# Attention phase: value projection done for two head groups at a time in two token halves, with a 17-column value/ones operand and a matching PV output layout

A Trainium2 kernel in raw Bass, reviewed for correctness before it was run.

## The reference

~~~python
import numpy as np
import jax
import jax.numpy as jnp
def _softmax(x, axis=-1):
    return jax.nn.softmax(x, axis=axis)
def _gelu(x):
    return jax.nn.gelu(x, approximate=True)
def _silu(x):
    return jax.nn.silu(x)
def _sigmoid(x):
    return jax.nn.sigmoid(x)
def _layernorm(x, axis=-1, eps=1e-05):
    m = jnp.mean(x, axis=axis, keepdims=True)
    v = jnp.var(x, axis=axis, keepdims=True)
    return (x - m) / jnp.sqrt(v + eps)
def _scatter_add(tgt, idx, src, axis=0):
    return tgt.at[idx].add(src)
def _segment_sum(src, seg, n):
    return jax.ops.segment_sum(src, seg, n)
kernel_name = 'mk_seq_postln_d1_jaxref_r4_78abd4'
def setup_inputs(seed: int=0):
    np.random.seed(seed)
    _w = jnp.asarray
    def _L0_attn_setup():
        import jax, jax.numpy as jnp
        import numpy as np
        N_HEAD = 16
        LATENT = 32
        def _rotate_half(x):
            xe = x[..., ::2]
            xo = x[..., 1::2]
            return jnp.stack((-xo, xe), axis=-1).reshape(x.shape)
        def _rope_tables(T, latent_dim, dtype):
            inv_freq = 1.0 / 10000.0 ** (jnp.arange(0, latent_dim, 2, dtype=jnp.float32) / latent_dim)
            t = jnp.arange(T, dtype=jnp.float32)
            freqs = jnp.outer(t, inv_freq)
            cos = jnp.repeat(jnp.cos(freqs), 2, axis=-1)[:, :latent_dim]
            sin = jnp.repeat(jnp.sin(freqs), 2, axis=-1)[:, :latent_dim]
            return (cos.astype(dtype), sin.astype(dtype))
        key = jax.random.key(seed)
        ks = jax.random.split(key, 14)
        C = 256
        hd = C // N_HEAD
        L = LATENT
        s = 0.02
        return {'x': jax.random.normal(ks[0], (4, 512, C), jnp.float32), 'c_attn_w': jax.random.normal(ks[1], (3 * C, C), jnp.float32) * s, 'c_attn_b': jnp.zeros((3 * C,), jnp.float32), 'q2l_w': jax.random.normal(ks[2], (L, hd), jnp.float32) * s, 'q2l_b': jnp.zeros((L,), jnp.float32), 'kv2l_w': jax.random.normal(ks[3], (L, hd), jnp.float32) * s, 'kv2l_b': jnp.zeros((L,), jnp.float32), 'l2o_w': jax.random.normal(ks[4], (hd, L), jnp.float32) * s, 'l2o_b': jnp.zeros((hd,), jnp.float32), 'wqk_w': jax.random.normal(ks[5], (L, L), jnp.float32) * s, 'wqk_b': jnp.zeros((L,), jnp.float32), 'cproj_w': jax.random.normal(ks[6], (C, C), jnp.float32) * s, 'cproj_b': jnp.zeros((C,), jnp.float32)}
    _L0_attn_in = _L0_attn_setup()
    def _L0_ffn_setup():
        import jax, jax.numpy as jnp
        import numpy as np
        DIM = 256
        E = 8
        K = 2
        EPS = 1e-05
        def _ln(x, g, b):
            mu = jnp.mean(x, axis=-1, keepdims=True)
            var = jnp.mean(jnp.square(x - mu), axis=-1, keepdims=True)
            return (x - mu) * jax.lax.rsqrt(var + EPS) * g + b
        key = jax.random.key(seed)
        ks = jax.random.split(key, 8)
        H = 2 * DIM
        s_in = 1.0 / np.sqrt(DIM)
        s_h = 1.0 / np.sqrt(H)
        return {'x': jax.random.normal(ks[0], (2, 512, DIM), dtype=jnp.float32), 'gate_w': jax.random.uniform(ks[1], (DIM, E), minval=-s_in, maxval=s_in, dtype=jnp.float32), 'w1': jax.random.uniform(ks[2], (E, DIM, H), minval=-s_in, maxval=s_in, dtype=jnp.float32), 'b1': jax.random.uniform(ks[3], (E, H), minval=-s_in, maxval=s_in, dtype=jnp.float32), 'ln1_g': jnp.ones((E, H), dtype=jnp.float32), 'ln1_b': jnp.zeros((E, H), dtype=jnp.float32), 'w2': jax.random.uniform(ks[4], (E, H, DIM), minval=-s_h, maxval=s_h, dtype=jnp.float32), 'b2': jax.random.uniform(ks[5], (E, DIM), minval=-s_h, maxval=s_h, dtype=jnp.float32), 'ln_g': jnp.ones((DIM,), dtype=jnp.float32), 'ln_b': jnp.zeros((DIM,), dtype=jnp.float32)}
    _L0_ffn_in = _L0_ffn_setup()
    _d = {'L0_attn_x': _L0_attn_in['x'], 'L0_attn_c_attn_w': _L0_attn_in['c_attn_w'], 'L0_attn_c_attn_b': _L0_attn_in['c_attn_b'], 'L0_attn_q2l_w': _L0_attn_in['q2l_w'], 'L0_attn_q2l_b': _L0_attn_in['q2l_b'], 'L0_attn_kv2l_w': _L0_attn_in['kv2l_w'], 'L0_attn_kv2l_b': _L0_attn_in['kv2l_b'], 'L0_attn_l2o_w': _L0_attn_in['l2o_w'], 'L0_attn_l2o_b': _L0_attn_in['l2o_b'], 'L0_attn_wqk_w': _L0_attn_in['wqk_w'], 'L0_attn_wqk_b': _L0_attn_in['wqk_b'], 'L0_attn_cproj_w': _L0_attn_in['cproj_w'], 'L0_attn_cproj_b': _L0_attn_in['cproj_b'], 'L0_ffn_gate_w': _L0_ffn_in['gate_w'], 'L0_ffn_w1': _L0_ffn_in['w1'], 'L0_ffn_b1': _L0_ffn_in['b1'], 'L0_ffn_ln1_g': _L0_ffn_in['ln1_g'], 'L0_ffn_ln1_b': _L0_ffn_in['ln1_b'], 'L0_ffn_w2': _L0_ffn_in['w2'], 'L0_ffn_b2': _L0_ffn_in['b2'], 'L0_ffn_ln_g': _L0_ffn_in['ln_g'], 'L0_ffn_ln_b': _L0_ffn_in['ln_b']}
    _x0 = _d['L0_attn_x']
    _d['L0_attn_x'] = jax.random.normal(jax.random.fold_in(jax.random.key(seed), 1), (8, 1024, 256), dtype=_x0.dtype)
    del _x0
    return _d
def reference(L0_attn_x, L0_attn_c_attn_w, L0_attn_c_attn_b, L0_attn_q2l_w, L0_attn_q2l_b, L0_attn_kv2l_w, L0_attn_kv2l_b, L0_attn_l2o_w, L0_attn_l2o_b, L0_attn_wqk_w, L0_attn_wqk_b, L0_attn_cproj_w, L0_attn_cproj_b, L0_ffn_gate_w, L0_ffn_w1, L0_ffn_b1, L0_ffn_ln1_g, L0_ffn_ln1_b, L0_ffn_w2, L0_ffn_b2, L0_ffn_ln_g, L0_ffn_ln_b):
    def _L0_attn_ref(x, c_attn_w, c_attn_b, q2l_w, q2l_b, kv2l_w, kv2l_b, l2o_w, l2o_b, wqk_w, wqk_b, cproj_w, cproj_b):
        import jax, jax.numpy as jnp
        import numpy as np
        N_HEAD = 16
        LATENT = 32
        def _rotate_half(x):
            xe = x[..., ::2]
            xo = x[..., 1::2]
            return jnp.stack((-xo, xe), axis=-1).reshape(x.shape)
        def _rope_tables(T, latent_dim, dtype):
            inv_freq = 1.0 / 10000.0 ** (jnp.arange(0, latent_dim, 2, dtype=jnp.float32) / latent_dim)
            t = jnp.arange(T, dtype=jnp.float32)
            freqs = jnp.outer(t, inv_freq)
            cos = jnp.repeat(jnp.cos(freqs), 2, axis=-1)[:, :latent_dim]
            sin = jnp.repeat(jnp.sin(freqs), 2, axis=-1)[:, :latent_dim]
            return (cos.astype(dtype), sin.astype(dtype))
        B, T, C = x.shape
        H = N_HEAD
        hd = C // H
        L = q2l_w.shape[0]
        qkv = x @ c_attn_w.T + c_attn_b
        q, k, v = jnp.split(qkv, 3, axis=2)
        def heads(t):
            return t.reshape(B, T, H, hd).transpose(0, 2, 1, 3)
        q, k, v = (heads(q), heads(k), heads(v))
        q_lat = q @ q2l_w.T + q2l_b
        k_lat = k @ kv2l_w.T + kv2l_b
        v_lat = v @ kv2l_w.T + kv2l_b
        cos, sin = _rope_tables(T, L, x.dtype)
        cos = cos[None, None]
        sin = sin[None, None]
        q_lat = q_lat * cos + _rotate_half(q_lat) * sin
        k_lat = k_lat * cos + _rotate_half(k_lat) * sin
        q_for_k = q_lat @ wqk_w.T + wqk_b
        att = jnp.einsum('bhql,bhkl->bhqk', q_for_k, k_lat) * L ** (-0.5)
        causal = jnp.tril(jnp.ones((T, T), dtype=bool))
        att = jnp.where(causal[None, None], att, -jnp.inf)
        att = jax.nn.softmax(att, axis=-1)
        y_lat = jnp.einsum('bhqk,bhkl->bhql', att, v_lat)
        y = y_lat @ l2o_w.T + l2o_b
        y = y.transpose(0, 2, 1, 3).reshape(B, T, C)
        return y @ cproj_w.T + cproj_b
    def _L0_ffn_ref(x, gate_w, w1, b1, ln1_g, ln1_b, w2, b2, ln_g, ln_b):
        import jax, jax.numpy as jnp
        import numpy as np
        DIM = 256
        E = 8
        K = 2
        EPS = 1e-05
        def _ln(x, g, b):
            mu = jnp.mean(x, axis=-1, keepdims=True)
            var = jnp.mean(jnp.square(x - mu), axis=-1, keepdims=True)
            return (x - mu) * jax.lax.rsqrt(var + EPS) * g + b
        shape = x.shape
        xf = x.reshape(-1, shape[-1])
        gates = jax.nn.softmax(xf @ gate_w, axis=-1)
        topw, topi = jax.lax.top_k(gates, K)
        topw = topw / jnp.sum(topw, axis=-1, keepdims=True)
        combine = jnp.sum(topw[:, :, None] * jax.nn.one_hot(topi, E, dtype=xf.dtype), axis=1)
        h = jnp.einsum('td,edh->teh', xf, w1) + b1
        h = _ln(h, ln1_g, ln1_b)
        h = jax.nn.gelu(h, approximate=False)
        y = jnp.einsum('teh,ehd->ted', h, w2) + b2
        out = jnp.einsum('ted,te->td', y, combine)
        out = _ln(out + xf, ln_g, ln_b)
        return out.reshape(shape)
    x = L0_attn_x
    x = _layernorm(x + _L0_attn_ref(x, L0_attn_c_attn_w, L0_attn_c_attn_b, L0_attn_q2l_w, L0_attn_q2l_b, L0_attn_kv2l_w, L0_attn_kv2l_b, L0_attn_l2o_w, L0_attn_l2o_b, L0_attn_wqk_w, L0_attn_wqk_b, L0_attn_cproj_w, L0_attn_cproj_b), axis=-1)
    x = _layernorm(x + _L0_ffn_ref(x, L0_ffn_gate_w, L0_ffn_w1, L0_ffn_b1, L0_ffn_ln1_g, L0_ffn_ln1_b, L0_ffn_w2, L0_ffn_b2, L0_ffn_ln_g, L0_ffn_ln_b), axis=-1)
    return x
_drawn_inputs = setup_inputs
def setup_inputs(seed=0):
    import zlib
    import numpy as np
    out = dict(_drawn_inputs(seed))
    spreads = {'L0_attn_c_attn_b': (0.0, 0.8),
     'L0_attn_q2l_b': (0.0, 0.8),
     'L0_attn_kv2l_b': (0.0, 0.8),
     'L0_attn_l2o_b': (0.0, 0.1),
     'L0_attn_wqk_b': (0.0, 0.8),
     'L0_attn_cproj_b': (0.0, 0.1),
     'L0_ffn_ln1_g': (1.0, 0.2),
     'L0_ffn_ln1_b': (0.0, 0.569),
     'L0_ffn_ln_g': (1.0, 0.2),
     'L0_ffn_ln_b': (0.0, 0.1)}
    factors = {'L0_attn_c_attn_w': 8.0,
     'L0_attn_q2l_w': 8.0,
     'L0_attn_kv2l_w': 8.0,
     'L0_attn_l2o_w': 7.786,
     'L0_attn_wqk_w': 8.0,
     'L0_ffn_b1': 6.037,
     'L0_ffn_b2': 5.949}
    for name, (base, spread) in spreads.items():
        noise = np.random.default_rng([zlib.crc32(name.encode()), seed]).standard_normal(out[name].shape)
        drawn = base * np.exp(spread * noise) if base else spread * noise
        out[name] = jnp.asarray(drawn.astype(out[name].dtype))
    for name, factor in factors.items():
        out[name] = (out[name] * factor).astype(out[name].dtype)
    return out
~~~

## The kernel before

This version passed the check below.

Parts that the change does not touch are left out, as marked.

~~~python
from contextlib import ExitStack
import numpy as np
import concourse.bass as bass
from concourse import mybir
F32, F32R, BF16 = mybir.dt.float32, mybir.dt.float32r, mybir.dt.bfloat16
I32, U32 = mybir.dt.int32, mybir.dt.uint32
ACT = mybir.ActivationFunctionType
ALU = mybir.AluOpType
AX_X = mybir.AxisListType.X
P = 128
B, T, C = 8, 1024, 256
NH, HD, L = 16, 16, 32
HG = P // L
GROUPS = NH // HG
KC = C // P
TB = T // P
HALF = 512
E, H = 8, 512
FC = H // P
TILES = B * TB
MAX_TILES = 2 * TILES + E
HALF_TILES = MAX_TILES // 2
CG = 4
EXPERT_LOADS = ("w1", "w2", "ln1_g", "ln1_b")
BF16_BITS = ("ident_bf", "mask", "mask_T", "before", "ones")
EPS = 1e-5
NEG = -1e30
STEPS = [(0, (0, 1)), (0, (2, 3)), (1, (0, 1)), (1, (2, 3)), (1, (4, 5)), (1, (6, 7))]
S_FIRST, S_LAST = 3, 23
SLOTS = 3
N_TILES = (11, 1)
C_FIRST = (2, 7)
A_FIRST = 10
def weight_phase(nc, dram, wts, consts):
    with ExitStack() as ctx:
        sb = lambda name, shape, dt=F32: ctx.enter_context(nc.sbuf_tensor(name, shape, dt))
        sem = lambda name: ctx.enter_context(nc.semaphore(name))
        wn = sb("wn", [P, 6, C])
        bd_lat = sb("bd_lat", [P, 2, 2 * P])
        kv_bd = sb("kv_bd", [P, 2, P])
        lo_bd = sb("lo_bd", [P, 2, P])
        b_cols = sb("b_cols", [P, 6])
        lat_b = sb("lat_b", [P, 2])
        bv_rep = sb("bv_rep", [P, 2, P])
        kvb_rep = sb("kvb_rep", [P, 2, P])
# ... lines 46 to 49 left out
        lat_ps = [ctx.enter_context(nc.psum_tensor(f"lat_ps{i}", [P, HALF], F32)) for i in range(4)]
        vo_ps = [ctx.enter_context(nc.psum_tensor(f"vo_ps{i}", [P, HALF], F32)) for i in range(2)]
        m_ps = ctx.enter_context(nc.psum_tensor("m_ps", [P, HALF], F32))
        b_ps = ctx.enter_context(nc.psum_tensor("b_ps", [P, HALF], F32))
# ... lines 54 to 94 left out
        def _(dve):
# ... lines 96 to 100 left out
            for kc in range(KC):
                for side in range(2):
                    nc.vector.tensor_copy(wts["lat_hi"][:, kc, side, :], lat_ps[2 * kc + side][:]).then_inc(hi_ready, 1)
                nc.vector.tensor_copy(wts["vo_hi"][:, kc, :], vo_ps[kc][:, 0:C]).then_inc(hi_ready, 1)
            dve.wait_ge(hi_ready, 3 * KC)
            for kc in range(KC):
                for side in range(2):
                    nc.vector.tensor_tensor(wts["lat_lo"][:, kc, side, :], lat_ps[2 * kc + side][:],
                                            wts["lat_hi"][:, kc, side, :].bitcast(F32), ALU.subtract)
                nc.vector.tensor_tensor(wts["vo_lo"][:, kc, :], vo_ps[kc][:, 0:C],
                                        wts["vo_hi"][:, kc, :].bitcast(F32), ALU.subtract)
            for side in range(2):
                nc.vector.tensor_scalar(wts["lat_bias"][:, side, :], b_ps[:, GROUPS * side:GROUPS * side + GROUPS],
                                        lat_b[:, side:side + 1], None, ALU.add)
            nc.vector.memset(wts["eps"][:], EPS)
            nc.vector.tensor_tensor(wts["vo_bias"][:], b_ps[:, 2 * P:4 * P], lo_b[:], ALU.add).then_inc(split, 1)
            dve.wait_ge(split, 1)
def attention_phase(nc, dram, wts, consts, x1_dram, logits_dram, inv_dram):
    with ExitStack() as ctx:
        sb = lambda name, shape, dt=F32: ctx.enter_context(nc.sbuf_tensor(name, shape, dt))
        sem = lambda name: ctx.enter_context(nc.semaphore(name))
        x_raw = sb("x_raw", [P, T])
        x_hi = sb("x_hi", [P, KC, T], F32R)
        x_lo = sb("x_lo", [P, KC, T], F32R)
        u = [sb(f"u{s}", [P, T]) for s in range(2)]
        u_rot = sb("u_rot", [P, T])
        hi = [sb(f"qk_hi{s}", [P, T], F32R) for s in range(2)]
        q_stack = sb("q_stack", [3 * L + 2, 2, HG, T], F32R)
        k_stack = sb("k_stack", [3 * L + 2, 2, HG, T], F32R)
        v_ones = sb("v_ones", [P, 2, TB, HG, 2 * HD])
        probs = sb("probs", [P, 2, HG, 2 * HALF])
        neg_max_a = sb("neg_max_a", [P, HG * TB])
        neg_max_b = sb("neg_max_b", [P, HG * TB])
        neg_max = sb("neg_max", [P, HG * TB])
        max_hi = sb("max_hi", [HG * TB, P], F32R)
        max_lo = sb("max_lo", [HG * TB, P], F32R)
        sums = sb("sums", [P, HALF // L])
        minus_one = sb("minus_one", [P, HALF // L])
        inv_rep = sb("inv_rep", [P, HALF])
        y_T = sb("y_T", [P, GROUPS, T])
        z = sb("z", [P, TB, C])
        z_stats = sb("z_stats", [P, TB, 6])
# ... lines 143 to 147 left out
        ring = [ctx.enter_context(nc.psum_tensor(f"ring{i}", [P, HALF], F32)) for i in range(SLOTS)]
        sc = [ctx.enter_context(nc.psum_tensor(f"scores_T{i}", [P, 2 * HALF], F32)) for i in range(2)]
        o_ps = ctx.enter_context(nc.psum_tensor("o_ps", [P, HALF], F32))
# ... lines 151 to 160 left out
        stacked = [sem(f"stacked{h}") for h in range(HG)]
        v_ready = sem("v_ready")
        max_taken, neg_max_ready = sem("max_taken"), sem("neg_max_ready")
        z_T_ready, logits_ready, logits_stored = sem("z_T_ready"), sem("logits_ready"), sem("logits_stored")
# ... lines 165 to 169 left out
        sums_loaded, inv_ready, inv_stored = sem("sums_loaded"), sem("inv_ready"), sem("inv_stored")
        inv_loaded, y_ready, exponent_set = sem("inv_loaded"), sem("y_ready"), sem("exponent_set")
        z_ready, stats_ready, mv_ready = sem("z_ready"), sem("stats_ready"), sem("mv_ready")
        std_ready, rstd_ready, x1_ready, x1_stored = (sem("std_ready"), sem("rstd_ready"), sem("x1_ready"),
                                                      sem("x1_stored"))
        def step_blocks(s):
            c, pair = STEPS[s]
            return c, [(kb, max(HALF * c, P * kb), HALF * (c + 1) - max(HALF * c, P * kb)) for kb in pair]
        def stage_a():
            return [("U", 0, 0), ("U", 0, 1), ("U", 1, 0), ("U", 1, 1)]
        def stage_s():
            return [("S", h, qb, part) for h in range(HG) for qb in range(TB) for part in range(1 + qb // 4)]
        def unit_items(scores, project, batch_in, batch_out, start=False):
            items, s_items = [], stage_s() if scores else []
            extra = {i: [] for i in range(24)}
            if project:
                for i, it in enumerate(stage_a()):
                    extra[A_FIRST + i].append(it)
            if batch_out:
                for tb in range(TB):
                    extra[C_FIRST[tb // 4] + tb % 4].append(("C", tb))
                extra[17].append(("NORM_Z",))
                for pair in range(TB // 2):
                    extra[18 + pair].append(("ZT", pair))
                    extra[19 + pair].append(("G", pair))
            if not start:
                extra[N_TILES[1]].append(("N", 1))
            extra[N_TILES[0]].append(("N", 0))
            for i, it in enumerate(s_items):
                extra[S_FIRST + i * (S_LAST - S_FIRST) // len(s_items)].append(it)
            if scores:
                extra[0].append(("V",))
                extra[22].append(("MT",))
            if project:
                extra[23] += [("WQ", 0), ("WQ", 1), ("ROPE_K",)]
            if batch_in:
                extra[0].append(("X", 0))
                extra[A_FIRST - 1].append(("X", 1))
            for s in range(6):
                for h in range(HG):
                    items.append(("B", s, h))
                    if h == 1 and s:
                        items.append(("PV", s - 1))
                    items += extra[HG * s + h]
            return items + [("PV", 5)]
        RING = {"V", "U", "WQ", "S", "MT", "C", "ZT", "G"}
        uses = lambda items: sum(it[0] in RING for it in items)
        PROLOGUE = ([("X", 0), ("X", 1)] + stage_a() + [("WQ", 0), ("WQ", 1), ("ROPE_K",)],
                    stage_a() + [("WQ", 0), ("WQ", 1), ("ROPE_K",)], [("V",)] + stage_s() + [("MT",)])
        def program(emit, loop):
            r = 0
            for items, g in zip(PROLOGUE, (2, 3, 3)):
                emit(items, -1, g, (r, 0, 0))
                r += uses(items)
            head = unit_items(True, True, False, False, start=True)
            emit(head, 0, 0, (r, 0, 0))
            r += uses(head)
            body = [(unit_items(True, True, g == 2, g == 0), g) for g in (1, 2, 3, 0)]
            per = sum(uses(items) for items, _ in body)
            assert per % SLOTS == 0
            with loop(0, B - 1, 1) as b:
                at = r
                for items, g in body:
                    emit(items, b + 1 if g == 0 else b, g, (at, per, b))
                    at += uses(items)
            r += per * (B - 1)
            for g in (1, 2, 3):
                tail = unit_items(g < 3, g < 2, False, False)
                emit(tail, B - 1, g, (r, 0, 0))
                r += uses(tail)
            emit([("C", tb) for tb in range(4)] + [("N", 1)] + [("C", tb) for tb in range(4, TB)] + [("NORM_Z",)]
                 + [(kind, pair) for pair in range(TB // 2) for kind in ("ZT", "G")], B, 0, (r, 0, 0))
        def use(first, k):
            at, per, b = first
            return at + k + (per * b if per else 0), (at + k) % SLOTS
        def wait_apart(eng, signal, value):
            value = value if isinstance(value, int) else eng.to_reg(value)
            eng.wait_ge(begun, 1)
            eng.wait_ge(signal, value)
        def before(b):
            return isinstance(b, int) and b < 0
        def first_group(b, g):
            return before(b) and g == 2
        def first_unit(b, g):
            return isinstance(b, int) and b == 0 and g == 0
        block = ctx.enter_context(nc.Block())
        @block.sync
        def _(sp):
# ... lines 258 to 261 left out
            def load_residual(b):
                sp.dma_start(z[:], dram["x"][b].rearrange("(tb p) c -> p tb c", p=P)).then_inc(res_loaded, 16)
            def swap_rows(m):
                for s in range(2):
# ... lines 266 to 270 left out
            def stack(m, par, first, heads=range(HG)):
# ... lines 272 to 275 left out
                for h in heads:
                    rows = slice(L * h, L * h + L)
                    for stk, i, src in ((q_stack, 0, hi[0]), (q_stack, 1, hi[0]), (q_stack, 2, u[0]),
                                        (k_stack, 0, hi[1]), (k_stack, 1, u[1]), (k_stack, 2, hi[1])):
                        sp.dma_start(stk[L * i:L * i + L, par, h, :].bitcast(F32),
                                     src[rows, :].bitcast(F32)).then_inc(stacked[h], 16)
            def max_rows(m, par):
                wait(max_lo_ready, m + 1)
                for row, src in ((3 * L, max_hi), (3 * L + 1, max_lo)):
                    sp.dma_start(q_stack[row:row + 1, par, :, :].bitcast(F32), src[:].bitcast(F32)).then_inc(max_row, 16)
            def store(b):
                wait(x1_ready, TB * b + TB)
                sp.dma_start(x1_dram[b].rearrange("(tb p) c -> p tb c", p=P), z[:]).then_inc(x1_stored, 16)
            def store_logits(b):
                wait(logits_ready, TB // 2 * (b + 1))
                sp.dma_start(logits_dram[b].rearrange("tb p e -> p tb e"), logits[:]).then_inc(logits_stored, 16)
            load_x(0, 0)
            load_residual(0)
# ... lines 294 to 318 left out
            for g in (1, 2, 3):
                n = 4 * (B - 1) + g
                if g < 3:
                    stack(n + 1, (g + 1) % 2, False)
                if g < 2:
                    swap_rows(n + 2)
                if g < 3:
                    max_rows(n + 1, (g + 1) % 2)
            store(B - 1)
            store_logits(B - 1)
            wait(x1_stored, 16 * B)
            wait(logits_stored, 16 * B)
        @block.tensor
        def _(pe):
            recent = []
            def read_by(it, n, b):
                kind = it[0]
                if kind == "V":
                    return v_ready, n + 2
                if kind == "U":
                    return u_ready[it[1]], 2 * (n + 2) + it[2] + 1
                if kind == "WQ":
                    return q_lo_ready, 2 * (n + 2) + it[1] + 1
                if kind == "S":
                    return max_taken, 48 * (n + 1) + stage_s().index(it) + 1
                if kind == "MT":
                    return max_lo_ready, n + 2
                signal = {"C": z_ready, "ZT": z_T_ready, "G": logits_ready}[kind]
                each = TB if kind == "C" else TB // 2
                return signal, each * (b - 1) + it[1] + 1
            def emit(items, b, g, first):
                n = 4 * b + g
                k = 0
                if first[1] and g == 1:
                    recent[:] = [read_by(it, n - 1, b) for it in (("MT",), ("WQ", 0), ("WQ", 1))]
                for it in items:
                    kind = it[0]
# ... lines 356 to 362 left out
                    if kind == "B":
                        s, h = it[1:]
                        t = 24 * n + HG * s + h
                        if s == 0 and h == 0:
                            pe.wait_ge(max_row, 32 * n + 32)
                            if first_unit(b, g):
                                pe.wait_ge(ones_set, 1)
                        if not (first_unit(b, g) and HG * s + h < 2):
                            pe.wait_ge(exp_done, t - 1)
                        c, blocks = step_blocks(s)
                        dst = sc[(HG * s + h) % 2]
                        for j, (kb, q0, w) in enumerate(blocks):
                            cols = slice(HALF - w, HALF) if j == 0 else slice(HALF, HALF + w)
                            diag = P * kb >= HALF * c
                            last = nc.tensor.matmul(dst[:, cols], k_stack[:, g % 2, h, P * kb:P * kb + P],
                                                    q_stack[:, g % 2, h, q0:q0 + w], start=True, stop=not diag)
                            if diag:
                                last = nc.tensor.matmul(dst[:, cols.start:cols.start + P], consts["ident_bf"][:],
                                                        consts["mask_T"][:], start=False, stop=True)
                        last.then_inc(sc_full, 1)
                    elif kind == "PV":
                        s = it[1]
                        c, blocks = step_blocks(s)
                        pe.wait_ge(exp_done, 24 * n + HG * s + HG)
                        if s == 0:
                            pe.wait_ge(v_ready, n + 1)
                        if s == 2 or s == 0 and not first_unit(b, g):
                            pe.wait_ge(o_read, 2 * n + c)
                        for j, (kb, q0, w) in enumerate(blocks):
                            cols = slice(HALF - w, HALF) if j == 0 else slice(HALF, HALF + w)
                            for h in range(HG):
                                last = nc.tensor.matmul(o_ps[32 * h:32 * h + 32, q0 - HALF * c:HALF],
                                                        v_ones[:, g % 2, kb, h, :], probs[:, s % 2, h, cols],
                                                        start=kb == 0, stop=kb == 4 * c + 3)
                        last.then_inc(pv_done, 1)
                    elif kind == "V":
                        gm = (g + 1) % 4
                        for tb in range(TB):
                            t = slice(P * tb, P * tb + P)
                            terms = [(a, w_, kc) for kc in range(KC) for a, w_ in
                                     ((x_hi, wts["vo_hi"]), (x_hi, wts["vo_lo"]), (x_lo, wts["vo_hi"]))]
                            for i, (a, w_, kc) in enumerate(terms):
                                last = nc.tensor.matmul(out[:, 64 * tb:64 * tb + 64], a[:, kc, t],
                                                        w_[:, kc, 64 * gm:64 * gm + 64], start=i == 0, stop=i == 5)
                        last.then_inc(ring_full, 1)
                    elif kind == "U":
                        side, half = it[1:]
                        gm = (g + 2) % 4
                        if gm == 0 and side == 0 and half == 0:
                            pe.wait_ge(x_lo_ready, 2 * b + 4)
                        cols = slice(HALF * half, HALF * half + HALF)
                        m_cols = slice(P * gm, P * gm + P)
                        terms = [(w_, a, kc) for kc in range(KC) for w_, a in
                                 ((wts["lat_hi"], x_hi), (wts["lat_hi"], x_lo), (wts["lat_lo"], x_hi))]
                        for i, (w_, a, kc) in enumerate(terms):
                            last = nc.tensor.matmul(out[:], w_[:, kc, side, m_cols], a[:, kc, cols],
                                                    start=i == 0, stop=i == 5)
                        last.then_inc(ring_full, 1)
                    elif kind == "WQ":
                        half = it[1]
                        if half == 0:
                            pe.wait_ge(rope_done[0], n + 3)
                        nc.tensor.matmul(out[:], wts["wqk"][:], u[0][:, HALF * half:HALF * half + HALF],
                                         start=True, stop=True).then_inc(ring_full, 1)
                    elif kind == "S":
                        h, qb, part = it[1:]
# ... lines 429 to 442 left out
                    elif kind == "C":
                        tb = it[1]
                        if tb % 4 == 0:
                            pe.wait_ge(y_ready, 8 * b - (tb == 0))
                        for gy in range(GROUPS):
                            last = nc.tensor.matmul(out[:, 0:C], y_T[:, gy, P * tb:P * tb + P], wts["cproj"][:, gy, :],
# ... lines 449 to 467 left out
        def _(act):
            def emit(items, b, g, first):
# ... lines 470 to 472 left out
                for it in items:
# ... lines 474 to 487 left out
                    elif kind == "U":
# ... lines 489 to 493 left out
                        nc.scalar.activation(u[side][:, HALF * half:HALF * half + HALF], src[:], ACT.Identity,
                                             bias=wts["lat_bias"][:, side, gm:gm + 1]).then_inc(u_ready[side], 1)
                    elif kind == "ROPE_K":
                        act.wait_ge(rope_done[1], n + 3)
                        nc.scalar.activation(hi[1][:], u[1][:], ACT.Identity).then_inc(k_hi_ready, 1)
                    elif kind == "WQ":
                        cols = slice(HALF * it[1], HALF * it[1] + HALF)
                        act.wait_ge(ring_full, number + 1)
                        nc.scalar.activation(hi[0][:, cols], src[:], ACT.Identity,
                                             bias=wts["q_bias"][:, 0:1]).then_inc(q_hi_ready, 1)
                    elif kind == "MT":
                        act.wait_ge(ring_full, number + 1)
                        if not before(b):
                            act.wait_ge(max_row, 32 * (n + 1))
                        nc.scalar.activation(max_hi[:], src[0:HG * TB, 0:P], ACT.Identity).then_inc(max_hi_ready, 1)
                    elif kind == "N":
                        c = it[1]
# ... lines 511 to 517 left out
                    elif kind == "NORM_Z":
                        act.wait_ge(mv_ready, TB * b)
                        nc.scalar.activation(z_std[:], z_mv[:, :, 1], ACT.Sqrt,
                                             bias=wts["eps"][:, 0:1]).then_inc(std_ready, 1)
            program(emit, act.Fori)
        @block.vector
        def _(dve):
            def emit(items, b, g, first):
# ... lines 526 to 528 left out
                for it in items:
                    kind = it[0]
                    if kind in RING:
                        number, slot = use(first, k)
                        k += 1
                        src = ring[slot]
                        if kind != "U":
                            if kind == "MT":
                                dve.wait_ge(max_taken, 48 * (n + 2))
                                nc.vector.tensor_tensor(neg_max[:], neg_max_a[:], neg_max_b[:],
                                                        ALU.min).then_inc(neg_max_ready, 1)
                            dve.wait_ge(ring_full, number + 1)
                    if kind == "X":
                        kc = it[1]
                        dve.wait_ge(x_loaded, 16 * (2 * b + kc + 3))
                        nc.vector.tensor_copy(x_hi[:, kc, :], x_raw[:]).then_inc(x_hi_ready, 1)
                        dve.wait_ge(x_hi_ready, 2 * b + kc + 3)
                        nc.vector.tensor_tensor(x_lo[:, kc, :], x_raw[:], x_hi[:, kc, :].bitcast(F32),
                                                ALU.subtract).then_inc(x_lo_ready, 1)
                    elif kind == "V":
                        gv = (g + 1) % 4
                        bias = wts["vo_bias"][:, 64 * gv:64 * gv + 64].rearrange("p (h d) -> p h d", h=HG)
                        nc.vector.tensor_tensor(v_ones[:, gv % 2, :, :, 0:HD],
                                                src[:].rearrange("p (t h d) -> p t h d", t=TB, h=HG),
                                                bias.unsqueeze(1).to_broadcast([P, TB, HG, HD]),
                                                ALU.add).then_inc(v_ready, 1)
                    elif kind == "ROPE_K":
                        dve.wait_ge(k_hi_ready, n + 3)
                        nc.vector.tensor_tensor(u[1][:].bitcast(F32R), u[1][:], hi[1][:].bitcast(F32),
                                                ALU.subtract).then_inc(k_lo_ready, 1)
                    elif kind == "WQ":
                        cols = slice(HALF * it[1], HALF * it[1] + HALF)
                        dve.wait_ge(q_hi_ready, 2 * (n + 2) + it[1] + 1)
                        nc.vector.scalar_tensor_tensor(out=u[0][:, cols].bitcast(F32R), in0=src[:], scalar=wts["q_bias"][:, 0:1],
                                                       in1=hi[0][:, cols].bitcast(F32), op0=ALU.add,
                                                       op1=ALU.subtract).then_inc(q_lo_ready, 1)
                    elif kind == "S":
                        h, qb, part = it[1:]
                        w = min(HALF * part + HALF, P * (qb + 1)) - HALF * part
                        dst = (neg_max_a, neg_max_b)[part]
                        nc.vector.tensor_reduce(dst[:, TB * h + qb:TB * h + qb + 1], src[:, 0:w], AX_X, ALU.max,
                                                negate=True).then_inc(max_taken, 1)
                    elif kind == "MT":
                        dve.wait_ge(max_hi_ready, n + 2)
                        nc.vector.tensor_tensor(max_lo[:], src[0:HG * TB, 0:P], max_hi[:].bitcast(F32),
                                                ALU.subtract).then_inc(max_lo_ready, 1)
                    elif kind == "C":
                        tb = it[1]
                        done = TB * (b - 1) + tb + 1
                        if tb == 0:
                            dve.wait_ge(res_loaded, 16 * b)
                        nc.vector.tensor_tensor(z[:, tb, :], src[:, 0:C], z[:, tb, :], ALU.add).then_inc(z_ready, 1)
                        dve.wait_ge(z_ready, done)
                        nc.vector.bn_stats(z_stats[:, tb, :], z[:, tb, :]).then_inc(stats_ready, 1)
                        wait_apart(dve, stats_ready, done)
                        nc.vector.bn_aggr(z_mv[:, tb, :], z_stats[:, tb, :]).then_inc(mv_ready, 1)
                    elif kind == "ZT":
                        pair = it[1] % 2
                        nc.vector.tensor_copy(z_T[:, 2 * pair:2 * pair + 2, :],
                                              src[:].rearrange("p (t c) -> p t c", t=2)).then_inc(z_T_ready, 1)
                    elif kind == "G":
                        nc.vector.tensor_copy(logits[:, 2 * it[1]:2 * it[1] + 2, :],
                                              src[:, 0:2 * E].rearrange("p (t e) -> p t e", t=2)).then_inc(logits_ready, 1)
                    elif kind == "NORM_Z":
                        dve.wait_ge(std_ready, b)
                        nc.vector.reciprocal(z_rstd[:], z_std[:]).then_inc(rstd_ready, 1)
                        dve.wait_ge(rstd_ready, b)
                        for tb in range(TB):
                            nc.vector.tensor_scalar(z[:, tb, :], z[:, tb, :], z_mv[:, tb, 0:1], z_rstd[:, tb:tb + 1],
                                                    ALU.subtract, ALU.mult).then_inc(x1_ready, 1)
            nc.vector.memset(v_ones[:], 1.0)
            nc.vector.memset(neg_max_b[:], -NEG).then_inc(begun, 1)
            program(emit, dve.Fori)
        @block.gpsimd
        def _(pool):
            def rotate(m, s):
                pool.wait_ge(rot_loaded[s], 32 * m + 32)
                nc.gpsimd.tensor_tensor(u[s][:], u[s][:], consts["cos"][:], ALU.mult).then_inc(cos_done[s], 1)
                nc.gpsimd.tensor_tensor(u_rot[:], u_rot[:], consts["sin"][:], ALU.mult).then_inc(sin_done[s], 1)
                pool.wait_ge(cos_done[s], m + 1)
                pool.wait_ge(sin_done[s], m + 1)
                nc.gpsimd.tensor_tensor(u[s][:], u[s][:], u_rot[:], ALU.add).then_inc(rope_done[s], 1)
            nc.gpsimd.memset(k_stack[3 * L:3 * L + 2, :, :, :].bitcast(F32), 1.0).then_inc(ones_set, 1)
            pool.wait_ge(ones_set, 1)
            nc.gpsimd.memset(minus_one[:], -1.0).then_inc(exponent_set, 1)
            pool.wait_ge(exponent_set, 1)
            def divide(m, gy, c):
                done = 2 * m + c + 1
                cols = slice(HALF * c, HALF * c + HALF)
                wait_apart(pool, o_read, done)
                pool.dma_start(sums[:], y_T[HD:P:L, gy, cols]).then_inc(sums_loaded, 16)
                pool.wait_ge(sums_loaded, 16 * done)
                nc.gpsimd.tensor_tensor(sums[:], sums[:], minus_one[:], ALU.pow).then_inc(inv_ready, 1)
# ... lines 622 to 624 left out
                pool.dma_start(inv_rep[:], inv_dram.rearrange("(h a) t -> h (a t)", h=HG).unsqueeze(1)
                               .to_broadcast([HG, L, HALF])).then_inc(inv_loaded, 16)
                pool.wait_ge(inv_loaded, 16 * done)
                nc.gpsimd.tensor_tensor(y_T[:, gy, cols], y_T[:, gy, cols], inv_rep[:], ALU.mult).then_inc(y_ready, 1)
                pool.wait_ge(y_ready, done)
            def emit(items, b, g, first):
# ... lines 631 to 637 left out
def routing_phase(nc, dram, logits_dram, experts, routes, token_of_slot):
    with ExitStack() as ctx:
        sb = lambda name, shape, dt=F32: ctx.enter_context(nc.sbuf_tensor(name, shape, dt))
        sem = lambda name: ctx.enter_context(nc.semaphore(name))
# ... lines 642 to 666 left out
        within_ps = ctx.enter_context(nc.psum_tensor("within_ps", [P, HALF], F32))
        count_ps = ctx.enter_context(nc.psum_tensor("count_ps", [P, HALF], F32))
        tok_ps = ctx.enter_context(nc.psum_tensor("tok_ps", [P, HALF], F32))
# ... lines 670 to 695 left out
        def _(pe):
# ... lines 697 to 699 left out
            nc.tensor.matmul(within_ps[:], before[:], flat, start=True, stop=True)
            nc.tensor.matmul(count_ps[:], ones[:], flat, start=True, stop=True).then_inc(counted, 1)
            pe.wait_ge(tok_f_ready, 1)
            for a in range(2):
# ... lines 704 to 722 left out
        def _(dve):
            steps = [0]
            def then(ins):
                steps[0] += 1
                ins.then_inc(step, 1)
                dve.wait_ge(step, steps[0])
            def over_tiles(a):
# ... lines 730 to 802 left out
def expert_phase(nc, experts, routes, x1_rows, y_rows):
    with ExitStack() as ctx:
        sb = lambda name, shape, dt=F32: ctx.enter_context(nc.sbuf_tensor(name, shape, dt))
        sem = lambda name: ctx.enter_context(nc.semaphore(name))
# ... lines 807 to 816 left out
        ps = lambda name: [ctx.enter_context(nc.psum_tensor(f"{name}{a}", [P, HALF], F32)) for a in range(2)]
# ... lines 818 to 874 left out
        def _(pe):
            def expert(j, ja, ji):
                return pe.value_load(routes["expert"][0:1, bass.ds(HALF_TILES * ja + ji, 1)], min_val=0, max_val=E - 1)
            def step(k, i, a):
# ... lines 879 to 887 left out
                if within(k + 1):
# ... lines 889 to 896 left out
                    nc.tensor.matmul(h_ps[ja][:], routes["ones2"][:], experts["b1"][:, bass.ds(e, 1), :],
                                     start=False, stop=True).then_inc(h_full, 1)
                if within(k):
                    pe.wait_ge(h_norm_ready, k + 1)
# ... lines 901 to 906 left out
                if within(k - 1):
# ... lines 908 to 915 left out
                    nc.tensor.matmul(y_ps[ja][:, 0:C], routes["ones2"][:], experts["b2"][:, bass.ds(e, 1), :],
                                     start=False, stop=True).then_inc(y_full, 1)
            walk(step, pe, -2, MAX_TILES + 1)
        @block.scalar
# ... lines 920 to 932 left out
        def _(dve):
            def step(k, i, a):
# ... lines 935 to 941 left out
                if within(k + 1):
# ... lines 943 to 947 left out
                    dve.wait_ge(mv_done, j + 1)
                    nc.vector.tensor_scalar(h_ve[ja][:], h_mv[ja][:, 1:2], EPS, None, ALU.add).then_inc(ve_done, 1)
                if within(k - 1):
                    j, ja, ji = k - 1, 1 - a, (i if a else i - 1)
# ... lines 952 to 964 left out
def combine_phase(nc, dram, routes, x1_dram, y_rows, out):
    with ExitStack() as ctx:
        sb = lambda name, shape, dt=F32: ctx.enter_context(nc.sbuf_tensor(name, shape, dt))
        sem = lambda name: ctx.enter_context(nc.semaphore(name))
# ... lines 969 to 1003 left out
        def _(pool):
            nc.gpsimd.memset(half[:], -0.5).then_inc(half_set, 1)
            pool.wait_ge(half_set, 1)
            def fetch(n):
# ... lines 1008 to 1017 left out
            for n in range(n_groups):
                if n + 1 < n_groups:
                    fetch(n + 1)
                for i in range(2):
                    pool.wait_ge(ve_ready, 2 * n + i + 1)
                    nc.gpsimd.tensor_tensor(rstd[:, i, :], ve[:, i, :], half[:], ALU.pow).then_inc(rstd_ready, 1)
        @block.vector
        def _(dve):
            steps = [0]
            def mark(ins):
                steps[0] += 1
                ins.then_inc(step, 1)
            def settle():
                dve.wait_ge(step, steps[0])
            def normalise(i, n, src):
                for t in range(CG):
                    mark(nc.vector.bn_stats(stats[:, i, t, :], src[:, t, :]))
# ... lines 1035 to 1037 left out
                settle()
                nc.vector.tensor_scalar(ve[:, i, :], mv[:, i, :, 1], EPS, None, ALU.add).then_inc(ve_ready, 1)
                dve.wait_ge(rstd_ready, 2 * n + i + 1)
            dve.wait_ge(gb_loaded, 32)
# ... lines 1042 to 1080 left out
def attention_weights(ctx, nc, routes):
    sb = lambda name, shape, dt=F32: ctx.enter_context(nc.sbuf_tensor(name, shape, dt))
# ... lines 1083 to 1091 left out
def build(nc, dram, out):
    dram = {k: ap.bitcast(BF16) if k in BF16_BITS else ap for k, ap in dram.items()}
    x1 = nc.dram_tensor("x1", (B, T, C), F32).ap()
    logits = nc.dram_tensor("gate_logits", (B, TB, P, E), F32).ap()
    inverses = nc.dram_tensor("inverses", (P, HALF // L), F32).ap()
    token_of_slot = nc.dram_tensor("token_of_slot", (MAX_TILES * P, 1), I32).ap()
    y_rows = nc.dram_tensor("y_rows", (MAX_TILES * P, C), F32).ap()
    with ExitStack() as ctx:
        sb = lambda name, shape, dt=F32: ctx.enter_context(nc.sbuf_tensor(name, shape, dt))
# ... lines 1101 to 1106 left out
        with ExitStack() as ffn:
            sb = lambda name, shape, dt=F32: ffn.enter_context(nc.sbuf_tensor(name, shape, dt))
# ... lines 1109 to 1135 left out
def rope_tables():
# ... lines 1137 to 1139 left out
    sin = np.repeat(np.sin(freq), 2, axis=1).T * np.tile(np.array([-1, 1], np.float32), L // 2)[:, None]
    return np.tile(cos, (HG, 1)).astype(np.float32), np.tile(sin, (HG, 1)).astype(np.float32)
# ... lines 1142 to 1148 left out
def layouts(i):
# ... lines 1150 to 1160 left out
    d = {
# ... lines 1162 to 1166 left out
        "lat_b": np.stack([np.tile(a["L0_attn_q2l_b"], HG), np.tile(a["L0_attn_kv2l_b"], HG)], 1),
        "bv_rep": np.ascontiguousarray(np.repeat(bq[4:6].T[:, :, None], P, 2)),
        "kvb_rep": rows(np.repeat(np.tile(a["L0_attn_kv2l_b"], 8)[:, None], P, 1)),
        "lo_b": np.repeat(np.tile(a["L0_attn_l2o_b"], NH)[None], P, 0),
        "wqk_bd": block_diag(a["L0_attn_wqk_w"].T, HG), "wqk_b": np.tile(a["L0_attn_wqk_b"], HG)[:, None],
# ... lines 1172 to 1178 left out
def kernel(**inputs):
# ... lines 1180 to 1183 left out
    dram = {k: nc.dram_tensor("in_" + k, v.shape, mybir.dt.from_np(v.dtype), kind="ExternalInput").ap()
            for k, v in arrays.items()}
    out = nc.dram_tensor("out", (B, T, C), F32, kind="ExternalOutput").ap()
# ... lines 1187 to 1190 left out
~~~

## The change

The value projection used 64-column matmuls once per head group. It now runs once per pair of groups with 128 columns, in two items of four token tiles that each fill one ring bank, emitted only in units 1 and 3. `v_ones` is indexed by pair and by group within the pair, and it keeps one ones column instead of sixteen so that its size stays nearly the same. PV therefore writes 17 rows per head, and `o_ps` is zeroed once so that the unwritten rows stay defined for the full-height copy to `y_T`.

~~~diff
--- before.py
+++ after.py
@@ -29,8 +29,9 @@
 S_FIRST, S_LAST = 3, 23
 SLOTS = 3
 N_TILES = (11, 1)
 C_FIRST = (2, 7)
+V_TILES = (0, 3)
 A_FIRST = 10
 def weight_phase(nc, dram, wts, consts):
     with ExitStack() as ctx:
         sb = lambda name, shape, dt=F32: ctx.enter_context(nc.sbuf_tensor(name, shape, dt))
@@ -126,9 +127,9 @@
         u_rot = sb("u_rot", [P, T])
         hi = [sb(f"qk_hi{s}", [P, T], F32R) for s in range(2)]
         q_stack = sb("q_stack", [3 * L + 2, 2, HG, T], F32R)
         k_stack = sb("k_stack", [3 * L + 2, 2, HG, T], F32R)
-        v_ones = sb("v_ones", [P, 2, TB, HG, 2 * HD])
+        v_ones = sb("v_ones", [P, 2, TB, 2, HG, HD + 1])
         probs = sb("probs", [P, 2, HG, 2 * HALF])
         neg_max_a = sb("neg_max_a", [P, HG * TB])
         neg_max_b = sb("neg_max_b", [P, HG * TB])
         neg_max = sb("neg_max", [P, HG * TB])
@@ -178,9 +179,9 @@
         def stage_a():
             return [("U", 0, 0), ("U", 0, 1), ("U", 1, 0), ("U", 1, 1)]
         def stage_s():
             return [("S", h, qb, part) for h in range(HG) for qb in range(TB) for part in range(1 + qb // 4)]
-        def unit_items(scores, project, batch_in, batch_out, start=False):
+        def unit_items(scores, project, batch_in, batch_out, values, start=False):
             items, s_items = [], stage_s() if scores else []
             extra = {i: [] for i in range(24)}
             if project:
                 for i, it in enumerate(stage_a()):
@@ -196,10 +197,12 @@
                 extra[N_TILES[1]].append(("N", 1))
             extra[N_TILES[0]].append(("N", 0))
             for i, it in enumerate(s_items):
                 extra[S_FIRST + i * (S_LAST - S_FIRST) // len(s_items)].append(it)
+            if values:
+                for half in range(2):
+                    extra[V_TILES[half]].append(("V", half))
             if scores:
-                extra[0].append(("V",))
                 extra[22].append(("MT",))
             if project:
                 extra[23] += [("WQ", 0), ("WQ", 1), ("ROPE_K",)]
             if batch_in:
@@ -214,18 +217,18 @@
             return items + [("PV", 5)]
         RING = {"V", "U", "WQ", "S", "MT", "C", "ZT", "G"}
         uses = lambda items: sum(it[0] in RING for it in items)
         PROLOGUE = ([("X", 0), ("X", 1)] + stage_a() + [("WQ", 0), ("WQ", 1), ("ROPE_K",)],
-                    stage_a() + [("WQ", 0), ("WQ", 1), ("ROPE_K",)], [("V",)] + stage_s() + [("MT",)])
+                    stage_a() + [("WQ", 0), ("WQ", 1), ("ROPE_K",)], [("V", 0), ("V", 1)] + stage_s() + [("MT",)])
         def program(emit, loop):
             r = 0
             for items, g in zip(PROLOGUE, (2, 3, 3)):
                 emit(items, -1, g, (r, 0, 0))
                 r += uses(items)
-            head = unit_items(True, True, False, False, start=True)
+            head = unit_items(True, True, False, False, False, start=True)
             emit(head, 0, 0, (r, 0, 0))
             r += uses(head)
-            body = [(unit_items(True, True, g == 2, g == 0), g) for g in (1, 2, 3, 0)]
+            body = [(unit_items(True, True, g == 2, g == 0, g % 2 == 1), g) for g in (1, 2, 3, 0)]
             per = sum(uses(items) for items, _ in body)
             assert per % SLOTS == 0
             with loop(0, B - 1, 1) as b:
                 at = r
@@ -233,9 +236,9 @@
                     emit(items, b + 1 if g == 0 else b, g, (at, per, b))
                     at += uses(items)
             r += per * (B - 1)
             for g in (1, 2, 3):
-                tail = unit_items(g < 3, g < 2, False, False)
+                tail = unit_items(g < 3, g < 2, False, False, g == 1)
                 emit(tail, B - 1, g, (r, 0, 0))
                 r += uses(tail)
             emit([("C", tb) for tb in range(4)] + [("N", 1)] + [("C", tb) for tb in range(4, TB)] + [("NORM_Z",)]
                  + [(kind, pair) for pair in range(TB // 2) for kind in ("ZT", "G")], B, 0, (r, 0, 0))
@@ -333,9 +336,9 @@
             recent = []
             def read_by(it, n, b):
                 kind = it[0]
                 if kind == "V":
-                    return v_ready, n + 2
+                    return v_ready, n + 2 + it[1]
                 if kind == "U":
                     return u_ready[it[1]], 2 * (n + 2) + it[2] + 1
                 if kind == "WQ":
                     return q_lo_ready, 2 * (n + 2) + it[1] + 1
@@ -383,28 +386,28 @@
                     elif kind == "PV":
                         s = it[1]
                         c, blocks = step_blocks(s)
                         pe.wait_ge(exp_done, 24 * n + HG * s + HG)
-                        if s == 0:
-                            pe.wait_ge(v_ready, n + 1)
+                        if s == 0 and g % 2 == 0:
+                            pe.wait_ge(v_ready, n + 2)
                         if s == 2 or s == 0 and not first_unit(b, g):
                             pe.wait_ge(o_read, 2 * n + c)
                         for j, (kb, q0, w) in enumerate(blocks):
                             cols = slice(HALF - w, HALF) if j == 0 else slice(HALF, HALF + w)
                             for h in range(HG):
-                                last = nc.tensor.matmul(o_ps[32 * h:32 * h + 32, q0 - HALF * c:HALF],
-                                                        v_ones[:, g % 2, kb, h, :], probs[:, s % 2, h, cols],
+                                last = nc.tensor.matmul(o_ps[L * h:L * h + HD + 1, q0 - HALF * c:HALF],
+                                                        v_ones[:, g // 2, kb, g % 2, h, :], probs[:, s % 2, h, cols],
                                                         start=kb == 0, stop=kb == 4 * c + 3)
                         last.then_inc(pv_done, 1)
                     elif kind == "V":
-                        gm = (g + 1) % 4
-                        for tb in range(TB):
+                        pair, half = (g + 1) % 4 // 2, it[1]
+                        for tb in range(4 * half, 4 * half + 4):
                             t = slice(P * tb, P * tb + P)
                             terms = [(a, w_, kc) for kc in range(KC) for a, w_ in
                                      ((x_hi, wts["vo_hi"]), (x_hi, wts["vo_lo"]), (x_lo, wts["vo_hi"]))]
                             for i, (a, w_, kc) in enumerate(terms):
-                                last = nc.tensor.matmul(out[:, 64 * tb:64 * tb + 64], a[:, kc, t],
-                                                        w_[:, kc, 64 * gm:64 * gm + 64], start=i == 0, stop=i == 5)
+                                last = nc.tensor.matmul(out[:, P * (tb % 4):P * (tb % 4) + P], a[:, kc, t],
+                                                        w_[:, kc, P * pair:P * pair + P], start=i == 0, stop=i == 5)
                         last.then_inc(ring_full, 1)
                     elif kind == "U":
                         side, half = it[1:]
                         gm = (g + 2) % 4
@@ -545,14 +548,17 @@
                         dve.wait_ge(x_hi_ready, 2 * b + kc + 3)
                         nc.vector.tensor_tensor(x_lo[:, kc, :], x_raw[:], x_hi[:, kc, :].bitcast(F32),
                                                 ALU.subtract).then_inc(x_lo_ready, 1)
                     elif kind == "V":
-                        gv = (g + 1) % 4
-                        bias = wts["vo_bias"][:, 64 * gv:64 * gv + 64].rearrange("p (h d) -> p h d", h=HG)
-                        nc.vector.tensor_tensor(v_ones[:, gv % 2, :, :, 0:HD],
-                                                src[:].rearrange("p (t h d) -> p t h d", t=TB, h=HG),
-                                                bias.unsqueeze(1).to_broadcast([P, TB, HG, HD]),
-                                                ALU.add).then_inc(v_ready, 1)
+                        pair, half = (g + 1) % 4 // 2, it[1]
+                        bias = wts["vo_bias"][:, P * pair:P * pair + P]
+                        for i in range(2):
+                            ins = nc.vector.tensor_tensor(
+                                v_ones[:, pair, 4 * half:4 * half + 4, i, :, 0:HD],
+                                src[:].rearrange("p (t i h d) -> p t i h d", t=4, i=2, h=HG)[:, :, i],
+                                bias[:, HALF // 8 * i:HALF // 8 * (i + 1)].rearrange("p (h d) -> p h d", h=HG)
+                                .unsqueeze(1).to_broadcast([P, 4, HG, HD]), ALU.add)
+                        ins.then_inc(v_ready, 1)
                     elif kind == "ROPE_K":
                         dve.wait_ge(k_hi_ready, n + 3)
                         nc.vector.tensor_tensor(u[1][:].bitcast(F32R), u[1][:], hi[1][:].bitcast(F32),
                                                 ALU.subtract).then_inc(k_lo_ready, 1)
@@ -596,8 +602,9 @@
                         for tb in range(TB):
                             nc.vector.tensor_scalar(z[:, tb, :], z[:, tb, :], z_mv[:, tb, 0:1], z_rstd[:, tb:tb + 1],
                                                     ALU.subtract, ALU.mult).then_inc(x1_ready, 1)
             nc.vector.memset(v_ones[:], 1.0)
+            nc.vector.memset(o_ps[:], 0.0)
             nc.vector.memset(neg_max_b[:], -NEG).then_inc(begun, 1)
             program(emit, dve.Fori)
         @block.gpsimd
         def _(pool):
~~~

## The check

The check is the build for the chip, then a run in the instruction-level simulator with its race detector on. The run must end, and the outputs must be finite and agree with the reference within bounds. The ways it can end:

A. it passes
B. a data race: two accesses to the same memory (SBUF, PSUM or DRAM) that nothing orders, a PSUM bank conflict among them
C. a semaphore race: a wait that different increments can meet, or an increment or clear that is not ordered with a wait and can change what the wait sees
D. deadlock or hang: instructions wait on each other for ever, whether the build finds the cycle, the simulator stops, or the run times out
E. NaN or inf turns up in an output or on the way
F. wrong values: finite, but they differ from the reference by more than the check allows
G. a read of memory that was never written or still holds another tile's data, or an access out of bounds
H. the build refuses the kernel: no space, an operand or instruction that the hardware rules do not allow, or a check of the builder such as low-precision accumulation
I. the chip stops the program with an error

## The review, before the run

**v_ready counts.** The vector engine increments once per half, on the second of its two `tensor_tensor` instructions.
- The prologue (n=-1) brings the count to 1, then 2. `n + 2 + it[1]` gives 1 and 2.
- Loop trip b starts at 2+4b. Unit 1 (n=4b+1) reaches 4b+3 and 4b+4; unit 3 (n=4b+3) reaches 4b+5 and 4b+6. `read_by` gives the same numbers.
- PV waits `n + 2` only for even g: 2 at n=0, 4b+4 at n=4b+2, 4b+6 at n=4b+4. Each covers both halves of the pair. Odd units read the pair awaited one unit earlier on the same in-order engine.
- The tail's unit 1 (n=29) supplies the last pair.

**v_ones reuse.** Unit 1 rewrites pair 1, last read by PV 5 of unit 3 of the previous batch, with unit 0 between. Unit 3 rewrites pair 0, last read in unit 1, with unit 2 between. The writer waits `ring_full, number + 1`, which the tensor engine signals after those PVs.

**x_hi/x_lo.** Unit 2 no longer holds a V before `("X", 0)`, so that implicit guard is gone. The last readers are now unit 1's U items at slots 10 to 13. The vector engine waits `ring_full` for MT at 22 and WQ at 23 of unit 1 before it reaches X, so those reads are finished. Unit 3's V reads the next batch after the tensor engine's `x_lo_ready` wait in unit 2.

**Ring.** The body uses 4·55 + 4 V + 16 = 240 items, and 240 % 3 = 0. The prologue gains one item and the head loses one, so the loop still starts at 118. Each unit before a loop trip still ends MT, WQ, WQ, which matches the `recent` reset.

**PSUM groups.** In V, each tb's six-matmul group closes before the next `start`, so clearing the bank's bits harms nothing. In PV each head has its own quadrant, and kb=0 covers all 512 columns. M=17 at partition 32h stays within one 32-column tile.

**o_ps rows 17–31.** No matmul writes these data. The Trainium skill's page on PSUM says that `first_mm` clears bits, not data, and that inactive partitions of a written quadrant keep their data. The memset zeros therefore persist. The memset precedes the first `v_ready` increment in vector order, and PE waits `v_ready` before its first PV. The scalar engine's read is ordered through that PV. The rows become 0·inv = 0, so `cproj` receives finite values.

**Sums.** `y_T[HD:P:L, ...]` reads rows 16, 48, 80 and 112, exactly where column `HD` of `v_ones` lands. V overwrites only `0:HD`, so the ones survive. `cproj` and its bias layout are not shown. A bias kept in rows 17–31 would be lost, but one in row 16 would still work.

**Layout.** Source columns are (t=4, i=2, h=4, d=16) = 512. The weight slice `P * pair` holds groups 2·pair and 2·pair+1. PV's `g // 2`, `g % 2` and the bias slice of 64·i agree. The destination strides are 136, 17 and 1, three free dimensions, as many as the old operands were written with. All operands are fp32 at element-aligned addresses.

**Deadlock.** V keeps its order on every engine, and no PV waits on a V emitted after it.

**Space.** This deserves the least trust. `v_ones` grows from 8192 to 2·8·2·4·17·4 = 8704 bytes per partition. The visible attention tensors, with weights and constants inferred from their uses, come to about 211 KiB before the change. The allocation lines that fix the true margin are not shown. The earlier version fitted, and 512 bytes more probably fits too.

Chances: A 82%, B 2%, C 1%, D 2%, E 2%, F 4%, G 1%, H 6%, I 0%.

Forecast: A

## The result

The version passed the check.

## Which parts matter

Each of these was run through the same check:

- the change without its part at lines 218 to 237 (from `stage_a() + [("WQ", 0), ("WQ", 1), ("ROPE_K",)], [("V",)] + stage_s() `) of the kernel before: was refused by the build ("IndexError: tuple index out of range /   line 469, in _: program(emit, pe.Fori) /   line 225, in program: emit(items, -1, g, (r, 0, 0))")

## Why

The change passes because four things that moved together still agree: the semaphore count, the buffer index, the token layout and the place of each V item in the order.

**v_ready.** The vector engine increments once per V item, on the second of its two adds (`ins.then_inc(v_ready, 1)`). The prologue brings the count to 2. In loop trip b, unit 1 takes it to 4b+4 and unit 3 to 4b+6. PV waits only in even units, through `pe.wait_ge(v_ready, n + 2)`: 2 at n=0, 4b+4 at n=4b+2, 4b+6 at n=4b+4. Each value means that both halves of the pair are in place. An odd unit needs no wait, because its pair was awaited one unit earlier on the same in-order engine.

**Ring banks.** `return v_ready, n + 2 + it[1]` gives each half its own value. With `n + 2` for both, the wait for half 1's bank would already be met by half 0's increment. The next item in that bank, three ring uses later, could then be written while the vector engine still reads half 1 (not run). The body still has 240 ring items and the loop still starts at 118, so the slots keep their phase.

**v_ones.** Unit 1 rewrites pair 1, whose last reader is PV 5 of the previous batch's unit 3, with unit 0 between. Unit 3 rewrites pair 0, last read in unit 1. The vector engine first waits `ring_full, number + 1` for that V, and the tensor engine signals it after those PVs.

**x_hi and x_lo.** V no longer stands in front of `("X", 0)` in unit 2. The last readers of the old batch are now unit 1's U items, and the vector engine passes the `ring_full` waits of unit 1's MT and WQ before X. V for the next batch sits in unit 3, behind the tensor engine's `pe.wait_ge(x_lo_ready, 2 * b + 4)` in unit 2. Moving it to the head of unit 2 would have read the old batch (not run).

**o_ps.** Each head now writes 17 of its 32 rows. `nc.vector.memset(o_ps[:], 0.0)` stands before every V in vector order, and the first PV waits for two `v_ready` increments, so the memset comes first. The Trainium skill's page "PSUM — Partial Sum Buffer" says that a starting matmul clears bits but not data, and leaves inactive partitions of a written quadrant untouched. The zeros in rows 17 to 31 therefore last.

**Layout.** Column `HD` of `v_ones` lands in rows 16, 48, 80 and 112, which `y_T[HD:P:L, gy, cols]` reads. Only `0:HD` is overwritten, so the ones survive. Source columns (t, i, h, d), the weight slice at `P * pair`, and PV's `g // 2` and `g % 2` name the same groups.

**What the runs settle.** Without its part at lines 218 to 237, the change was refused with an IndexError in the prologue, since `("V",)` has no half to index. That shows the prologue had to change with the V item. It tests none of the counts. No run left out the memset, the `n + 2` waits or the per-half `read_by`, so what each protects against rests on reading the code and on the full pass. The full-height read of `o_ps` lies in lines not printed.

## On a chip

The simulator pass does not show on silicon that rows 17 to 31 of each `o_ps` quadrant keep their zeros through every starting matmul; the PSUM page named under Why reports that behaviour as measured on trn2, though not for this kernel. Whether the paired projection is faster rests on nothing shown.

## The review in hindsight

The forecast was right. The deciding steps were the count of `v_ready` over prologue, loop trips and tail, and the search for orderings that the moved V used to give for free: "so that implicit guard is gone. The last readers are now unit 1's U items". The review then closed that gap with the MT and WQ waits.

The treatment of rows 17 to 31 was also sound. It tied the memset to the first PV through the vector engine's order and `v_ready`, and did not rest on the memset merely being there.

One real flaw is the space paragraph. It gives "about 211 KiB before the change" without setting that beside a limit. The skill's SBUF page puts usable space near 208 KiB per partition, so with the earlier version known to build, the estimate was either too high or counted against a different limit. The sound part of the argument was that the earlier version fitted and that the growth is 512 bytes, from 8192 to 8704.

## What to carry to other kernels

When one work item becomes two halves and moves to fewer units, recount its semaphore over prologue, loop and tail, and give each half its own release value. Look also for orderings that the old position supplied by accident, such as an item that stood in front of a buffer reload. Change every place that builds the item's tuple: the run with the old prologue was refused at build. When a matmul writes fewer rows than a later read covers, define the other rows first, check that this write is ordered before the matmuls and the read, and check that nothing else writes those rows; on trn2 a starting matmul clears status bits and not data.
